# Linear layer with selected low-rank adapters, followed by a second product

A Trainium2 kernel in raw Bass, and a series of changes to it. Each change is traced through the code, then its result is given.

The first phase runs 100 `W` steps in 14 rounds of block multiplication: two rounds use the eight-product form, and twelve use the seven-product form, which forms sums of blocks first. A step fills four PSUM banks on the tensor engine, and its results are evicted block by block into `acc` and stored to `y0` in DRAM. The second phase takes eight groups of four batches: `LA` and `LB` blocks form the low-rank term, `yadd` adds it and the bias to `y0` rows, and `S` blocks multiply the sum by the second weights. Operands are split into a high and a low part, and finished splits are counted on `s_lo`. The task lists are sorted by estimated times, and explicit semaphore waits order the engines and the load queue.

## The inputs

The reference program's inputs, by name, type and shape:

~~~text
x: float32 [32, 128, 2048]
itok_B_1_7: int32 [32]
itok_B_1_14: int32 [32]
L0_cond_weight: float32 [2048, 2048]
L0_cond_bias: float32 [2048]
L0_cond_lora_a_weights: float32 [8, 16, 2048]
L0_cond_lora_b_weights: float32 [8, 2048, 16]
L0_cond_scaling_factors: float32 [8]
L1_cond_weight: float32 [16, 2048, 2048]
~~~

## The kernel

This version passes the check below. Parts that the changes do not touch are left out, as marked.

~~~python
from contextlib import ExitStack
import concourse.bass as bass
from concourse import mybir
F32 = mybir.dt.float32
F32R = mybir.dt.float32r
I32 = mybir.dt.int32
ALU = mybir.AluOpType
P = 128
NB = 32
T = 16
HT = 8
G = 4
NG = 2
NQ = 8
NA = 8
RANK = 16
NW = 16
C1 = 4
PART = (1, 0, 3, 2)
NU = 8
K = 7
NRAW = 8
NS = 6
NOST = 4
IDS = 5 * NB + 3
STEP = 2048.0
WARM = 12
MM = 0.2267
STEP_US = 48 * MM
LEAD = 13.0
X_ROLE = {"b11": (0, 0), "b12": (0, 1), "b21": (1, 0), "b22": (1, 1)}
W_ROLE = {"a11": (0, 0), "a12": (0, 1), "a21": (1, 0), "a22": (1, 1)}
X_PLAIN = (("x", 0, 0), ("x", 1, 0), ("x", 0, 0), ("t", 0), ("x", 1, 1), ("x", 1, 1), ("t", 1))
X_ADDED = {2: (0, 1), 3: (1, 1), 4: (0, 1), 6: (1, 0)}
X_SAVED = {2: 0, 3: 1}
W_PLAIN = (("w", 0, 0), ("w", 0, 1), ("s", 0), ("s", 1), ("s", 2), ("s", 3), ("w", 1, 1))
UNIT = (1, 0, -1, 0, 1, 0, 1)
SLOT = ({"X": 0, "Y": 1, "Q": 2, "Z": 1}, {"X": 2, "Y": 1, "Q": 0, "Z": 1})
TARGET = ("X", "Y", "Q", "X", "X", "Z", "X")
HOME = {"Y": (0, 0), "Z": (0, 1), "X": (1, 0), "Q": (1, 1)}
MADE_OF = ((1, 0), (1, 1), (0, 0), (0, 1))
MADE_AS = (2, 0, 1, 3)
MADE_FROM = 10.0
MADE_EVERY = 18.0
class Eight:
    t = ("b11", "b21", "b11", "b21", "b12", "b22", "b12", "b22")
    w = ("a11", "a12", "a21", "a22", "a11", "a12", "a21", "a22")
    blk = (None, 0, None, 2, None, 1, None, 3)
    new_t = (0, 1, 4, 5)
    fresh = (0, 2, 4, 6)
    turn = (0, 2, 4, 6)
    first = (1, 3, 5, 7)
    last = {0: 1, 2: 3, 1: 5, 3: 7}
    x_need = ("b11", "b21", "b12", "b22")
    x_done = (("b11", 0), ("b21", 1), ("b12", 4), ("b22", 5))
    w_need = ("a11", "a12", "a21", "a22")
    w_done = (("a11", 4), ("a12", 5), ("a21", 6), ("a22", 7))
class Seven:
    t = ("b11", "b21", "b11", "b11", "b12", "b22", "b21")
    w = ("a11", "a12", "a11", "a21", "a11", "a12", "a22")
    blk = (0, 0, 1, 3, 3, 1, 2)
# ... lines 62 to 65 left out
    last = {0: 1, 1: 5, 3: 4, 2: 6}
    x_need = ("b11", "b12", "b22", "b21")
    x_done = (("b11", 3), ("b12", 4), ("b22", 5), ("b21", 6))
    w_need = ("a21", "a22", "a11", "a12")
    w_done = (("a21", 3), ("a11", 4), ("a12", 5), ("a22", 6))
PLAIN = (0, 1)
FORM = [Eight if q in PLAIN else Seven for q in range(NG * K)]
STEPS = [(q, i) for q in range(NG * K) for i in range(len(FORM[q].t))]
NSTEP = len(STEPS)
BEGIN = [STEPS.index((q, 0)) for q in range(NG * K)]
MADE = [(role, h) for role in FORM[2].w_need for h in range(2)]
def last_step(q, blk):
    return BEGIN[q] + FORM[q].last[blk]
def evicts(s):
    q, i = STEPS[s]
    return FORM[q].blk[i] is not None
def place_steps():
    sets, x_slot, x_step, prior_ev, prior_x = [], [], [], [], []
    side = slot = 1
    for s, (q, i) in enumerate(STEPS):
# ... lines 86 to 96 left out
        else:
            x_slot.append(x_slot[s - 2])
            x_step.append(x_step[s - 2])
            prior_x.append(None)
    if sets[-1] == 0:
        sets = [1 - k for k in sets]
# ... lines 103 to 105 left out
SETS, X_SLOT, X_STEP, PRIOR_EV, PRIOR_X = place_steps()
def place_tiles(needs, dones):
    slots, freed = [dict(zip(needs[0], range(4)))], [{}]
    for q in range(1, NG * K):
        was = dones[q - 1]
        slots.append({role: slots[-1][old] for role, (old, _) in zip(needs[q], was)})
        freed.append({role: (old, BEGIN[q - 1] + i) for role, (old, i) in zip(needs[q], was)})
    return slots, freed
XS, X_FREED = place_tiles([f.x_need for f in FORM], [f.x_done for f in FORM])
WS, W_FREED = place_tiles([f.w_need for f in FORM], [f.w_done for f in FORM])
def plan_blocks():
    blocks = []
    for s in range(NSTEP):
        for ot in range(4):
            blocks.append(("W", s, ot))
            if (s, ot) == (NSTEP - 5, 3):
                blocks += [("LA", 0, 0), ("LA", 0, 1)]
            if s == NSTEP - 1 and ot in (0, 1):
                blocks += [("LB", 0, 4 * ot + i) for i in range(4)]
    late = {0: {(1, 1): [8, 9], (1, 2): [10], (2, 0): [11], (2, 1): [12], (3, 0): [13], (3, 1): [14], (4, 0): [15]},
            2: {(1, 2): [8], (2, 2): [9], (3, 2): [10], (4, 1): [11], (4, 2): [12], (5, 2): [13], (6, 2): [14],
                (7, 2): [15]}}
    for q in range(NQ):
        for kc in range(C1):
            for u in range(NU):
                for j in range(3):
                    blocks.append(("S", q, kc, u, j))
                    if q == kc == 0:
                        blocks += [("LB", 0, ot) for ot in late[0].get((u, j), [])]
                    if q + 1 == NQ:
                        continue
                    if kc == 0 and (u, j) in (((0, 2), (5, 2)) if q else ((2, 2), (6, 2))):
                        blocks.append(("LA", q + 1, u // 4))
                    if kc == 1 and j == 2:
                        blocks.append(("LB", q + 1, u))
                    if kc == 2:
                        blocks += [("LB", q + 1, ot) for ot in late[2].get((u, j), [])]
    return blocks
def cost_of(b):
    if b[0] == "S":
        return (12 if b[4] == 0 else 6) * MM
    return {"W": 12 * MM, "LA": 2.1, "LB": 0.24}[b[0]]
def program(nc, xt, x1, a0, w0, w1, bt, bias, ids, scal, eye, out):
    blocks = plan_blocks()
    at = {b: n for n, b in enumerate(blocks)}
    ts, te, now = [], [], 0.0
    for b in blocks:
        ts.append(now)
        now += cost_of(b)
        te.append(now)
    end1 = te[at["W", NSTEP - 1, 3]]
    def t_of(s):
        if s < 0:
            return s * STEP_US
        return ts[at["W", s, 0]] if s < NSTEP else end1 + (s - NSTEP) * STEP_US
    def ev_key(s, ot):
        return te[at["W", s, ot if s == NSTEP - 1 else 3]] + 0.4 + 0.1 * ot
    def made_key(p):
        return MADE_FROM + MADE_EVERY * p
    def s_slot(b):
        return (3 * b[3] + b[4]) % NS
    def yadd_key(q, ot):
        key = te[at["LB", q, ot]] + 0.3
        if q == 0 and ot >= HT:
            key = max(key, end1 + (7.4 if ot < 12 else 17.0) + 0.2 * ot)
        return key
    def first_free(n):
        if n < 4:
            return max(s for s in range(NSTEP) if X_SLOT[s] == n // 2)
        return max(w for w in range(2 * NSTEP) if w % 3 == n - 4) // 2
    splits = []
    for s, (q, i) in enumerate(STEPS):
        for h in range(2):
            key = t_of(s) + (24 * h - 48) * MM + (3.2 if FORM[q] is Seven and (i, h) == (4, 0) else 0.25)
            splits.append((key - (6.0 if s == 0 else 0.0), "W", (s, h)))
        if X_STEP[s] == s:
            for c in range(2):
                splits.append((t_of(s - 1) + 0.2 + 1.6 * c - (6.0 if s == 0 else 0.0), "T", (s, c)))
    weights = [b for b in blocks if b[0] == "S"]
    for n, b in enumerate(weights):
        if n >= NS:
            m = n - NS
            prior = weights[m + 1] if b[4] == 1 else weights[m]
            free = te[at[prior]]
        else:
            free = te[at["W", first_free(n), 3]]
        key = end1 + 0.2 + 1.5 * (n - 2) if 2 <= n < NS else free + 0.2
        splits.append((max(key, ts[at[b]] - LEAD), "S", b[1:]))
    for q in range(NQ):
        for b in range(G):
            for half in range(2):
                if q == 0 and half == 0:
                    key = te[at["LB", 0, 7]] + 3.2 + 1.2 * b
                elif q == 0:
                    for part in range(2):
                        key = yadd_key(0, 11 + 4 * part) + 1.0 + 1.0 * b
                        splits.append((key, "Y", (0, 1, b, part)))
                    continue
                else:
                    key = te[at["S", q - 1, C1 - 1, 7 if half else 3, 2]] + (1.0 if half else 0.5) + 4.0 * b
                splits.append((key, "Y", (q, half, b, 2)))
        for half in range(2):
            for pair in range(2):
                if q == 0:
                    key = t_of(NSTEP - 2) + 3.0 + pair if half == 0 else te[at["LB", 0, 7]] + 0.3 + 8.3 * pair
                elif half == 0:
                    key = ts[at["S", q - 1, 1, 0, 0]] - 10.0 + 4.0 * pair
                else:
                    key = te[at["LB", q, 7]] + 0.5 + 2.0 * pair
                splits.append((key, "BS", (q, half, pair)))
    splits.sort(key=lambda t: (t[0], t[1], t[2]))
    number = {(kind, *index): n for n, (_, kind, index) in enumerate(splits)}
    split_key = {(kind, *index): key for key, kind, index in splits}
    def lo_key(*what):
        return split_key[what] + 1.2
    loads = []
    for q in range(NG * K):
        n = q % K
        for role in X_ROLE:
            for c in range(2):
                if q == 0:
                    key = -30.0 + {"b11": 1.5, "b21": 6.0, "b12": 16.0, "b22": 18.0}[role] + 1.2 * c
                else:
                    key = lo_key("T", X_FREED[q][role][1], c) + 1.5
                loads.append((key, "x", (q, role, c)))
                if n in X_SAVED:
                    loads.append((key + 22.0, "xsave", (q, role, c)))
        for role in W_ROLE:
            for h in range(2):
                if q == 0:
                    key = -30.0 + {"a11": 1.0, "a12": 4.0, "a21": 10.0, "a22": 13.0}[role] + 1.2 * h
                else:
                    key = lo_key("W", W_FREED[q][role][1], h) + 1.5
                loads.append((key, "w", (q, role, h)))
    for p in range(8):
        for i in range(4):
            loads.append((made_key(p) - 12.0 + 0.1 * i, "made", (p, i)))
        for i, after in ((1, 3.0), (0, 6.0), (2, 9.0), (3, 12.0)):
            loads.append((made_key(p) + after, "keep", (p, i)))
    tile_no = [None] * NRAW
    free_at = []
    for role in ("a21", "a11", "a12", "a22"):
        for h in range(2):
            step = BEGIN[-1] + dict(FORM[-1].w_done)[role]
            free_at.append((WS[NG * K - 1][role] * 2 + h, lo_key("W", step, h) + 1.0, ("W", step, h)))
    free_at = {k: (key, what) for k, key, what in free_at}
# ... lines 252 to 316 left out
    for s, (q, i) in enumerate(STEPS):
        if evicts(s):
            for ot in range(4):
                (fast if q % K in (0, 2) and i in FORM[q].first else slow).append((ev_key(s, ot), s, ot))
    fast.sort()
    slow.sort()
    ev_no = {(s, ot): i + 1 for rows in (fast, slow) for i, (_, s, ot) in enumerate(rows)}
    by_copy = {(s, ot) for _, s, ot in fast}
    def out_no(q, kc, b):
        return (q * C1 + kc) * G + b
    for g in range(NG):
        for name, n in (("Y", 1), ("Z", 5), ("X", 6), ("Q", 4)):
            for blk in range(4):
                key = ev_key(last_step(K * g + n, blk), 3) + 1.2
                if name == "Q":
                    key = max(k for k, kind, index in sums if kind == "w" and index[:2] == (g, blk)) + 3.0
                if name == "Z":
                    key = t_of(BEGIN[K * g + 6]) + (3.0 + 5.0 * blk if g == 0 else 1.5 * (0, 2, 3, 1)[blk] - 7.0)
                loads.append((key, "store", (g, name, blk)))
    la_key = ev_key(last_step(NG * K - 2, 2), 3) + 6.0
    for q in range(NQ):
        if q == 0:
            loads += [(la_key + kh, "la", (0, kh)) for kh in range(2)]
            for b in range(G):
                loads.append((la_key + 2.0, "xs", (0, 0, b)))
                loads.append((t_of(BEGIN[-1]) - 3.0, "xs", (0, 1, b)))
                loads.append((t_of(BEGIN[-1] + 3) + 5.0, "y", (0, 0, 2, b)))
                loads.append((ev_key(NSTEP - 2, 3) + 7.0, "y", (0, 1, 0, b)))
                loads.append((ev_key(NSTEP - 1, 3) + 3.0, "y", (0, 1, 1, b)))
        else:
            begin = ts[at["S", q - 1, 0, 0, 0]]
            first = te[at["LA", q - 1, 0]] + 45.0 if q > 1 else te[at["LA", 0, 0]] + 6.0
            second = te[at["LA", q - 1, 1]] + 30.0 if q > 1 else te[at["LA", 0, 1]] + 6.0
            loads.append((first, "la", (q, 0)))
            loads.append((second, "la", (q, 1)))
            for b in range(G):
                if q > 1:
                    loads.append((ts[at["S", q - 2, 2, 0, 0]] + 2.0 + 10.0 * b, "xs", (q, 0, b)))
                    loads.append((te[at["LA", q, 0]] + 0.5 + 5.0 * b, "xs", (q, 1, b)))
                    loads.append((lo_key("Y", q - 1, 0, b, 2) + 1.0 + 4.0 * b, "y", (q, 0, 2, b)))
                else:
                    loads.append((second + 2.0, "xs", (q, 0, b)))
                    loads.append((te[at["LA", q, 0]] + 0.5, "xs", (q, 1, b)))
                    loads.append((begin + 24.0 + 3.0 * b, "y", (q, 0, 2, b)))
                loads.append((begin + 46.0 + 9.0 * b, "y", (q, 1, 2, b)))
        for kc in range(C1):
            for b in range(G):
                end = te[at["S", q, kc, NU - 1, max(0, b - 1)]]
                loads.append((end + 3.0, "out", (q, kc, b)))
    loads.append((1.0, "const", ()))
    loads.sort(key=lambda t: (t[0], t[1], t[2]))
    with ExitStack() as ctx:
        def sem(name):
            return ctx.enter_context(nc.semaphore(name))
        def sb(name, shape, dt=F32, where=ctx):
            return where.enter_context(nc.sbuf_tensor(name, shape, dt))
# ... lines 373 to 410 left out
        bank = [ctx.enter_context(nc.psum_tensor(f"acc{i}", [P, 512], F32)) for i in range(8)]
# ... lines 412 to 443 left out
        w_sums = nc.dram_tensor("w_sums", (4, 2, 2, 2, P, 1024), F32).ap()
        x_sums = nc.dram_tensor("x_sums", (NG, 2, 2, 2, 2, P, 1024), F32).ap()
        y0 = nc.dram_tensor("y0", (NB, 2, P, 1024), F32).ap()
# ... lines 447 to 457 left out
        def x_tile(q, role, c):
            return xb[:, XS[q][role], c, :]
        def w_tile(q, role, h):
            return wb[:, WS[q][role], h, :]
        def x_ready(eng, q, role, c):
            if (q, role) in added_no:
                eng.wait_ge(s_xa[XS[q][role]][c], added_no[q, role])
            else:
                eng.wait_ge(s_xb[XS[q][role]][c], 16 * (q + 1))
        def x_saved(eng, q, role, c):
            if (q, role) in saved_no:
                eng.wait_ge(s_xv[XS[q][role]][c], saved_no[q, role])
        def w_loaded(eng, q, role, h):
            eng.wait_ge(s_wb[WS[q][role]][h], 16 * (q + 1))
        def w_ready(eng, q, role, h):
            if ("unit", q, role, h) in pool_no:
                eng.wait_ge(s_pool, pool_no["unit", q, role, h])
            else:
                w_loaded(eng, q, role, h)
        def ev_done(eng, s, ot):
            eng.wait_ge(s_copy if (s, ot) in by_copy else s_ev, ev_no[s, ot])
        def blk_view(slot, blk):
            return acc[:, slot, blk, :].rearrange("p (b m) -> p b m", b=G)
        def tile_view(slot, blk, ot):
            return blk_view(slot, blk)[:, :, P * ot:P * ot + P]
        def made_tile(p, i):
            c = (4 * (p % 2) + i) * 1024
            return acc[:, 2].rearrange("p k n -> p (k n)")[:, c:c + 1024]
        def made_loaded(eng, p, i):
            eng.wait_ge(s_ml[p % 2][i], 16 * (p // 2 + 1))
        def made_kept(eng, p, i):
            eng.wait_ge(s_mv[p % 2][i], 16 * (p // 2 + 1))
        def bank_at(s, ot):
            return bank[4 * SETS[s] + ot]
        def by_batch(t):
            return t[:].rearrange("p (b n) -> p b n", b=G)
        def lb_bank(q, ot):
            if ot < 8:
                return ot % 4
            return 4 + (ot % 4 if q else ot % 3)
        def la_bank(q):
            return bank[7] if q else bank[3]
        def acca_of(q, b):
            return la_bank(q)[32 * b:32 * b + 32, P * b:P * b + P]
        def s_bank(kc, b):
            return bank[4 * (kc % 2) + b]
        def x_half(q, kh, b):
            return ystage[:, 1, b, :] if (q, kh) == (0, 1) else xst[:, b, :]
        def load_order(eng, what, q):
            top = (NB, NW, NA, 2)[what]
            lo, hi = (G * q, G * q + G) if what < 3 else (q, q + 1)
            _, values = nc.values_load_multi_w_load_instructions(
                order_i[0:1, what, lo:hi], engines=[eng.engine], min_val=0, max_val=top - 1)
            return values
        def load_flags(eng, what, top):
            _, values = nc.values_load_multi_w_load_instructions(
                order_i[0:1, what, 0:NQ], engines=[eng.engine], min_val=0, max_val=top)
            return values
# ... lines 516 to 568 left out
        def _(eng):
            registers = {}
            def order(what, q):
                if (what, q) not in registers:
                    registers.pop((what, q - 3), None)
                    registers[what, q] = load_order(eng, what, q)
                return registers[what, q]
            def load_x(q, role, c):
                g, n = q // K, q % K
                slot = XS[q][role]
                if q:
                    was, s = X_FREED[q][role]
                    eng.wait_ge(s_lo, number["T", s, c] + 1)
                    x_saved(eng, q - 1, was, c)
                k, j = X_ROLE[role]
# ... lines 584 to 592 left out
            def save_x(q, role, c):
                k, j = X_ROLE[role]
                x_ready(eng, q, role, c)
                eng.dma_start(x_sums[q // K, X_SAVED[q % K], k, j, c], x_tile(q, role, c))\
                    .then_inc(s_xv[XS[q][role]][c], 16)
            def load_w(q, role, h):
                n = q % K
                if q:
                    eng.wait_ge(s_lo, number["W", W_FREED[q][role][1], h] + 1)
                o, k = W_ROLE[role]
                what = W_PLAIN[n]
# ... lines 604 to 610 left out
            def load_made(p, i):
                role, h = MADE[p]
                o, k = W_ROLE[role]
                if p >= 2:
                    made_kept(eng, p - 2, i)
                    eng.wait_ge(s_pool, pool_no["m4", p - 2])
                big_o, big_k = MADE_OF[i]
                eng.dma_start(made_tile(p, i), w0[2 * big_o + o, 2 * big_k + k, h]).then_inc(s_ml[p % 2][i], 16)
            def keep_made(p, i):
                role, h = MADE[p]
                o, k = W_ROLE[role]
                eng.wait_ge(s_pool, pool_no[("m2", "m1", "m3", "m4")[i], p])
                eng.dma_start(w_sums[MADE_AS[i], o, k, h], made_tile(p, i)).then_inc(s_mv[p % 2][i], 16)
            def store_y0(g, name, blk):
# ... lines 625 to 635 left out
                eng.dma_start(dst, blk_view(slot, blk)).then_inc(s_y0[slot][blk], 16)
            def y0_stored(slot, blks=range(4)):
                for blk in blks:
                    eng.wait_ge(s_y0[slot][blk], 64 if slot == 1 else 32)
            def load_raw(what):
                k, user = raw_of[what], raw_prior[what]
                eng.wait_ge(s_lo, number[user] + 1)
                if what[0] == "BS":
                    _, q, half, two = what
# ... lines 645 to 656 left out
            for key, kind, index in loads:
                if kind in ("raw", "la", "xs", "y") and not ordered:
                    ordered = True
                    eng.wait_ge(s_order, 4)
                if kind == "x":
                    if index[:2] != (0, "b11"):
                        load_x(*index)
                elif kind == "xsave":
# ... lines 665 to 669 left out
                elif kind == "keep":
                    keep_made(*index)
                elif kind == "store":
                    store_y0(*index)
                elif kind == "raw":
                    load_raw(index)
                elif kind == "la":
                    q, kh = index
                    if q == 0:
                        y0_stored(1)
                    else:
                        eng.wait_ge(s_mm, at["LA", q - 1, kh] + 1)
                    for b in range(G):
                        src = a0[bass.ds(order(2, q)[b], 1), b % 2, kh].rearrange("a p n -> (a p) n")
                        eng.dma_start(la_s[:, kh, b, :], src).then_inc(s_la[kh], 16)
                elif kind == "xs":
                    q, kh, b = index
                    if (q, kh, b) == (0, 1, 0):
                        y0_stored(0, (2, 3))
                    elif kh and q:
                        eng.wait_ge(s_mm, at["LA", q, 0] + 1)
                    elif q:
                        eng.wait_ge(s_mm, at["LA", q - 1, 1] + 1)
                    src = xt[bass.ds(order(0, q)[b], 1), kh].rearrange("a p n -> (a p) n")
                    eng.dma_start(x_half(q, kh, b), src).then_inc(s_xs[kh], 16)
                elif kind == "y":
                    q, half, part, b = index
                    cols = slice(0, 1024) if part == 2 else slice(512 * part, 512 * part + 512)
                    if q:
                        for p in (0, 1) if (q, half) == (1, 1) else (2,):
                            eng.wait_ge(s_lo, number["Y", q - 1, half, b, p] + 1)
                    elif b == 0 and half == 0:
                        y0_stored(0)
                    elif b == 0:
                        if part == 0:
                            eng.wait_ge(s_mm, at["LA", 0, 1] + 1)
                        y0_stored(2, (2 * part, 2 * part + 1))
                    done = s_ys[2 if part == 1 else half]
                    src = y0[bass.ds(order(0, q)[b], 1), half].rearrange("a p n -> (a p) n")
                    eng.dma_start(ystage[:, half, b, cols], src[:, cols]).then_inc(done, 16)
# ... lines 710 to 722 left out
        def _(eng):
# ... lines 724 to 726 left out
            def beside(eng, s):
                if s in before_ev:
                    eng.wait_ge(*before_ev[s])
                eng.wait_ge(s_mm, at["W", s, 3] + 1)
            for key, kind, index in adds:
# ... lines 732 to 751 left out
                elif kind == "s2":
                    q, h = index
                    beside(eng, BEGIN[q] - 1 + h)
                    eng.wait_ge(s_lo, number["W", BEGIN[q], h] + 1)
                    eng.wait_ge(s_pool, pool_no["s1", q, h])
                    s1, a11 = w_tile(q, "a21", h), w_tile(q, "a11", h)
                    ins = eng.tensor_tensor(a11, s1, a11, ALU.subtract)
                elif kind == "s4":
                    q, h = index
                    beside(eng, BEGIN[q] + 1)
                    eng.wait_ge(s_lo, number["W", BEGIN[q] + 1, h] + 1)
                    eng.wait_ge(s_pool, pool_no["s2", q, h])
                    s2, a12 = w_tile(q, "a11", h), w_tile(q, "a12", h)
                    ins = eng.tensor_tensor(a12, a12, s2, ALU.subtract)
                elif kind == "s3":
                    q, h = index
                    beside(eng, BEGIN[q] + 2)
                    eng.wait_ge(s_lo, number["W", BEGIN[q] + 2, h] + 1)
                    eng.wait_ge(s_pool, pool_no["s4", q, h])
                    s2, a22 = w_tile(q, "a11", h), w_tile(q, "a22", h)
# ... lines 772 to 800 left out
        def _(eng):
            for c in range(2):
                eng.dma_start(x_tile(0, "b11", c), x1[0, 0, 0, c]).then_inc(s_xb[0][c], 16)
            eng.wait_ge(s_ones, 1)
            eng.copy(tiny[:, 1:2], tiny[:, 0:1])
            for key, what, n, index in scalar_tasks:
# ... lines 807 to 847 left out
                elif kind == "Y":
                    q, half, b, part = index
                    last_ot = HT * half + (3 if part == 0 else 7)
                    eng.wait_ge(s_ya, T * q + last_ot + 1)
                    if q:
                        eng.wait_ge(s_mm, at["S", q - 1, C1 - 1, 7 if half else 3, 2] + 1)
# ... lines 854 to 856 left out
                    else:
                        eng.wait_ge(s_lo, number["T", NSTEP - 1, 1] + 1)
                elif kind == "BS":
                    q, half, two = index
                    if half:
                        eng.wait_ge(s_mm, at["LB", q, 7] + 1)
                    elif q:
                        eng.wait_ge(s_mm, at["LB", q - 1, 15] + 1)
                    else:
                        for blk in range(4):
# ... lines 867 to 888 left out
        def _(eng):
# ... lines 890 to 899 left out
            eng.wait_ge(s_key, 4)
            eng.tensor_scalar(odd_i, odd_i, 1, None, ALU.bitwise_and).then_inc(s_key, 1)
            eng.wait_ge(s_key, 5)
            eng.scalar_tensor_tensor(out=pair, in0=odd_i, scalar=STEP, in1=after,
# ... lines 904 to 910 left out
            eng.wait_ge(s_key, 8)
            eng.tensor_scalar(put, places, rank[:, 0:1], None, ALU.is_equal).then_inc(s_key, 1)
            eng.tensor_copy(wide, id7_col.to_broadcast([NB, P])).then_inc(s_key, 1)
            for key, what, n, index in vector_tasks:
# ... lines 915 to 938 left out
                if what in ("t1", "t2", "t3", "t4"):
# ... lines 940 to 946 left out
                    elif what == "t2":
                        eng.wait_ge(s_lo, number["T", BEGIN[q], c] + 1)
                        eng.wait_ge(s_sum, sum_no["t3", q, c])
                        x_saved(eng, q, "b11", c)
                        ins = eng.tensor_tensor(b11, b11, b12, ALU.add)
                    elif what == "t4":
                        eng.wait_ge(s_lo, number["T", BEGIN[q] + 1, c] + 1)
                        eng.wait_ge(s_sum, sum_no["t2", q, c])
                        x_saved(eng, q, "b21", c)
                        ins = eng.tensor_tensor(b21, b21, b11, ALU.subtract)
                    else:
                        eng.wait_ge(s_lo, number["T", BEGIN[q] + 2, c] + 1)
                        eng.wait_ge(s_sum, sum_no["t4", q, c])
                        ins = eng.tensor_tensor(b11, b22, b11, ALU.subtract)
# ... lines 961 to 977 left out
                if what == "low":
                    q, = index
                    eng.wait_ge(s_mm, at["LA", q, 1] + 1)
                    if q:
                        eng.wait_ge(s_mm, at["LB", q - 1, T - 1] + 1)
                    for b in range(G):
                        rows, cols = slice(32 * b, 32 * b + 32), slice(P * b, P * b + P)
# ... lines 985 to 996 left out
                if what == "yadd":
                    q, ot = index
                    eng.wait_ge(s_mm, at["LB", q, ot] + 1)
                    half = ot // HT
                    if q == 0 and ot >= 12:
# ... lines 1002 to 1005 left out
                    eng.scalar_tensor_tensor(out=v, in0=by_batch(bank[lb_bank(q, ot)]), scalar=bias_s[:, ot:ot + 1],
                                             in1=v, op0=ALU.add, op1=ALU.add).then_inc(s_ya, 1)
                    continue
                if what == "ev":
# ... lines 1010 to 1043 left out
                if kind == "BS":
                    _, two = index[1:]
                    src = raw[0:2 * RANK, raw_of[(kind,) + index], :]
                    eng.tensor_tensor(bs[64:96, two, :], src, bs[0:32, two, :], ALU.subtract).then_inc(s_lo, 1)
                    continue
                src, hi, lo = split_views(kind, index)
                eng.tensor_tensor(lo, src, hi, ALU.subtract).then_inc(s_lo, 1)
        @block.tensor
        def _(eng):
# ... lines 1053 to 1062 left out
            for blk in blocks:
                if blk[0] == "W":
# ... lines 1065 to 1072 left out
                    if blk == ("W", 1, 2):
                        eng.wait_ge(s_order, 2)
                    if blk == ("W", NSTEP - 8, 0):
                        eng.wait_ge(s_order, 4)
                        differ = load_flags(eng, 3, 1)
                    q, i = STEPS[s]
                    if ot == 0 and X_STEP[s] == s:
                        for c in range(2):
                            eng.wait_ge(s_lo, number["T", s, c] + 1)
                    if ot % 2 == 0:
                        eng.wait_ge(s_lo, number["W", s, ot // 2] + 1)
                    if PRIOR_EV[s] is not None:
                        ev_done(eng, PRIOR_EV[s], ot)
                    if (s, ot) == (NSTEP - 4, 3):
                        eng.wait_ge(s_low, 2)
                    k, c = (2 * s + ot // 2) % 3, ot % 2
                    dst = bank_at(s, ot)[:]
                    fresh = i in FORM[q].fresh
                    for kt in range(4):
                        col = 512 * c + P * ((kt - c) % 4)
                        wh, wl = ws1[:, k, 0, col:col + P], ws1[:, k, 1, col:col + P]
# ... lines 1094 to 1098 left out
                elif blk[0] == "LA":
                    _, q, kh = blk
                    eng.wait_ge(s_la[kh], 16 * G * (q + 1))
                    eng.wait_ge(s_xs[kh], 16 * G * (q + 1))
                    if q == 0 and kh == 0:
                        ev_done(eng, NSTEP - 6, 3)
                        eng.wait_ge(s_mask, 3)
                    elif q == 1 and kh == 0:
                        ev_done(eng, NSTEP - 1, 3)
                    elif kh == 0:
                        eng.wait_ge(s_ev1, out_no(q - 2, 3, 3) + 1)
                    for t in range(HT):
                        for b in range(G):
                            ins = eng.matmul(acca_of(q, b), la_s[:, kh, b, 32 * t:32 * t + 32],
                                             x_half(q, kh, b)[:, P * t:P * t + P],
                                             start=(kh == 0 and t == 0), stop=(kh == 1 and t == HT - 1),
                                             tile_position=(0, 32 * b), skip_group_check=True)
                    ins.then_inc(s_mm, 1)
                elif blk[0] == "LB":
                    _, q, ot = blk
                    half = ot // HT
                    dst = bank[lb_bank(q, ot)]
                    if ot == 0:
                        eng.wait_ge(s_low, 2 * q + 2)
                    if ot % HT == 0:
                        eng.wait_ge(s_lo, max(number["BS", q, half, two] for two in range(2)) + 1)
                    earlier = [o for o in range(HT * half, ot) if lb_bank(q, o) == lb_bank(q, ot)]
                    if earlier:
                        eng.wait_ge(s_ya, T * q + earlier[-1] + 1)
                    elif q == 0:
                        ev_done(eng, NSTEP - 1 if half else NSTEP - 2, lb_bank(q, ot) % 4)
                    else:
                        eng.wait_ge(s_ev1, out_no(q - 1, half, ot % 4) + 1)
                    for two in range(2):
                        cols = slice(2 * P * two, 2 * P * two + 2 * P)
                        ins = eng.matmul(dst[:, cols], bs[0:96, two, P * (ot % HT):P * (ot % HT) + P],
                                         lows[0:96, cols], start=True, stop=True, skip_group_check=True)
                    ins.then_inc(s_mm, 1)
                else:
                    _, q, kc, u, j = blk
                    lanes = ((0, 1), (2,), (3,))[j]
                    if u == 0:
                        for b in lanes:
                            if kc == 0:
                                if q:
                                    eng.wait_ge(s_ev1, out_no(q - 1, 2, b) + 1)
                                else:
                                    eng.wait_ge(s_ya, 4 + b + 1)
                            elif kc == 1:
                                if b == 3 and q + 1 < NQ:
                                    eng.wait_ge(s_low, 2 * q + 4)
                                elif q:
                                    eng.wait_ge(s_ev1, out_no(q - 1, 3, b) + 1)
                                else:
                                    eng.wait_ge(s_ya, T)
                            elif q + 1 < NQ:
                                eng.wait_ge(s_ya, T * (q + 1) + (4 if kc == 2 else 12) + b + 1)
                            else:
                                eng.wait_ge(s_ev1, out_no(q, kc - 2, b) + 1)
                    if kc == 0 and u in (0, 4):
                        for b in lanes:
                            part = 0 if q == 0 and u else 2
                            eng.wait_ge(s_lo, number["Y", q, u // 4, b, part] + 1)
                    if q == kc == 0 and u == 6:
                        for b in lanes:
                            eng.wait_ge(s_lo, number["Y", 0, 1, b, 1] + 1)
                    eng.wait_ge(s_lo, number[blk] + 1)
                    n = s_slot(blk)
                    for s2 in range(2):
                        unit = (2 * u + s2 + HT) % T
                        wh, wl = (ws2[:, n, w, 512 * s2:512 * s2 + 512] for w in range(2))
                        if j == 2:
                            slot = differ[q] + (n - 1)
                            wh, wl = (ws2[:, bass.ds(slot, 1), w, 512 * s2:512 * s2 + 512]
                                      .rearrange("p a n -> p (a n)") for w in range(2))
# ... lines 1174 to 1181 left out
def kernel(x, itok_B_1_7, itok_B_1_14, L0_cond_weight, L0_cond_bias, L0_cond_lora_a_weights,
# ... lines 1183 to 1198 left out
    arrays = {
# ... lines 1200 to 1207 left out
        "ids": c(np.hstack([np.tile(id14, (NB, 1)), id14[:, None], np.tile(at, (NB, 1)), at[:, None],
                            np.asarray(itok_B_1_7)[:, None], at[:, None] < at, STEP * (at[:, None] > at),
                            np.tile(places, (NB, 1))]).astype(np.int32)),
        "scal": c(np.broadcast_to(np.concatenate([np.asarray(L0_cond_scaling_factors), np.arange(NA)])
                                  .astype(np.float32), (P, 2 * NA))),
        "eye": np.tile(np.eye(P, dtype=np.float32), (1, 2)),
    }
    nc = bacc.Bacc("TRN2", target_bir_lowering=False, num_devices=1, dynamic_dma_scratch_size=1024)
    aps = {name: nc.dram_tensor(name, a.shape, mybir.dt.from_np(a.dtype), kind="ExternalInput").ap()
           for name, a in arrays.items()}
    o = nc.dram_tensor("out", (NB, P, T * P), F32, kind="ExternalOutput").ap()
# ... lines 1219 to 1222 left out
~~~

## The check

Each version is built for the chip and then run in the instruction-level simulator with its race detector on. The run must end, and the outputs must be finite and agree with the reference within bounds. A version can fail by a data race (a PSUM bank conflict among them), a semaphore race, a deadlock, NaN or inf, wrong values, a read of memory that it has not written, or a refusal by the build. The simulator fills memory that was never written with NaN and refuses most reads of bytes that still belong to an earlier tile.

## Change 1, to the kernel above

This one passes the check and is taken as given; some later changes start from it.

~~~diff
--- before.py
+++ after.py
@@ -42,6 +42,7 @@
 MADE_AS = (2, 0, 1, 3)
 MADE_FROM = 10.0
 MADE_EVERY = 18.0
+XS_AHEAD = 6.0
 class Eight:
     t = ("b11", "b21", "b11", "b21", "b12", "b22", "b12", "b22")
     w = ("a11", "a12", "a21", "a22", "a11", "a12", "a21", "a22")
@@ -338,7 +339,7 @@
         if q == 0:
             loads += [(la_key + kh, "la", (0, kh)) for kh in range(2)]
             for b in range(G):
-                loads.append((la_key + 2.0, "xs", (0, 0, b)))
+                loads.append((la_key - XS_AHEAD, "xs", (0, 0, b)))
                 loads.append((t_of(BEGIN[-1]) - 3.0, "xs", (0, 1, b)))
                 loads.append((t_of(BEGIN[-1] + 3) + 5.0, "y", (0, 0, 2, b)))
                 loads.append((ev_key(NSTEP - 2, 3) + 7.0, "y", (0, 1, 0, b)))
@@ -676,7 +677,7 @@
                 elif kind == "la":
                     q, kh = index
                     if q == 0:
-                        y0_stored(1)
+                        y0_stored(1, (2,))
                     else:
                         eng.wait_ge(s_mm, at["LA", q - 1, kh] + 1)
                     for b in range(G):
~~~

## Change 2, to the kernel above

~~~diff
--- before.py
+++ after.py
@@ -207,7 +207,7 @@
         for half in range(2):
             for pair in range(2):
                 if q == 0:
-                    key = t_of(NSTEP - 2) + 3.0 + pair if half == 0 else te[at["LB", 0, 7]] + 0.3 + 8.3 * pair
+                    key = t_of(NSTEP - 2) + 3.0 + pair if half == 0 else te[at["LB", 0, 7]] + 5.0 + 3.6 * pair
                 elif half == 0:
                     key = ts[at["S", q - 1, 1, 0, 0]] - 10.0 + 4.0 * pair
                 else:
~~~

For `q == 0`, the sort key of the first second-half `BS` split moves later, among the `Y` splits, while the second pair's key stays where it was. Two things are to be checked: whether the renumbered splits keep `s_lo` waits and the engines' task order free of a cycle, and whether each `raw` tile is reloaded only after its new `raw_prior` user has finished.

The moved split now sits at `te[at["LB", 0, 7]] + 5.0`. Between +0.3 and +5.0 stand only the `Y` splits of `b == 0` (+3.2) and `b == 1` (+4.4). Two `W` blocks, 5.44 long, follow `LB` 7, so this window closes 0.44 before `end1`. The `S` keys lie past `end1`, or for the first two possibly 10 or more before it. The split therefore trades places with two `Y` splits. These need `s_ya` at 8 and the last `T` split. `W` of step 99 already needs that `T` split, and `LB` 7 needs `s_ya` at 4. What is new in front is `yadd` 4 to 7, fed by `LB` 4 to 7 and by rows that `yadd` 3 already used. None of it waits for the second-half `BS`. `LB` 8 takes the `max` over both pairs, and pair 1 stays at +8.6.

`load_raw` waits for `number[user] + 1`, and `number` enumerates the newly sorted list. Each split adds one to `s_lo` from the in-order vector queue, so a reload's wait counts its user wherever that user now stands. `S` and `BS` splits keep their mutual order.

Verdict: it passes the check.

Result: the version passed the check.

## Change 3, to the kernel above

~~~diff
--- before.py
+++ after.py
@@ -686,6 +686,8 @@
                     q, kh, b = index
                     if (q, kh, b) == (0, 1, 0):
                         y0_stored(0, (2, 3))
+                    elif (q, kh, b) == (0, 0, 0):
+                        y0_stored(1, (0, 1))
                     elif kh and q:
                         eng.wait_ge(s_mm, at["LA", q, 0] + 1)
                     elif q:
~~~

Before the `xs` load `(0, 0, 0)`, the load queue gains a wait for the slot 1 stores of blocks 0 and 1. Two things are to be checked: whether all the stores that bring `s_y0[1][0]` and `s_y0[1][1]` to 64 are issued ahead of that wait, and whether the new `elif` leaves every other `xs` load its own wait.

`y0_stored(1, (0, 1))` asks for 64 on `s_y0[1][0]` and `s_y0[1][1]`. `SLOT` gives slot 1 to "Y" and "Z" for both values of `g`, so each block receives four stores of 16, which is 64. All are entries of the same sorted `loads`. The last, "Z" of `g == 1`, have keys `t_of(93) - 7.0` for block 0 and `t_of(93) - 4.0` for block 1. The new wait stands at `la_key + 2.0`, which is `t_of(93)` plus 8.7. Ahead of it, at `la_key` and `la_key + 1.0`, the same queue passes the two `la` loads, whose `y0_stored(1)` asks for 64 on all four blocks. Both counts are therefore complete when the queue arrives, and the wait cannot block.

The triple `(0, 0, 0)` has `q == 0` and `kh == 0`, so `elif kh and q:` and `elif q:` were false for it and it had no wait to lose. `(0, 1, 0)` is taken by the `if` above. Every other triple fails the new test and reaches its old branch. Only two satisfied waits are added.

Verdict: it passes the check.

Result: the version passed the check.

## Change 4, on top of change 1

~~~diff
--- before.py
+++ after.py
@@ -121,8 +121,8 @@
             blocks.append(("W", s, ot))
             if (s, ot) == (NSTEP - 5, 3):
                 blocks += [("LA", 0, 0), ("LA", 0, 1)]
-            if s == NSTEP - 1 and ot in (0, 1):
-                blocks += [("LB", 0, 4 * ot + i) for i in range(4)]
+            if s in (NSTEP - 3, NSTEP - 2) and ot == 2:
+                blocks += [("LB", 0, 4 * (s - NSTEP + 3) + i) for i in range(4)]
     late = {0: {(1, 1): [8, 9], (1, 2): [10], (2, 0): [11], (2, 1): [12], (3, 0): [13], (3, 1): [14], (4, 0): [15]},
             2: {(1, 2): [8], (2, 2): [9], (3, 2): [10], (4, 1): [11], (4, 2): [12], (5, 2): [13], (6, 2): [14],
                 (7, 2): [15]}}
@@ -195,12 +195,13 @@
     for q in range(NQ):
         for b in range(G):
             for half in range(2):
-                if q == 0 and half == 0:
-                    key = te[at["LB", 0, 7]] + 3.2 + 1.2 * b
-                elif q == 0:
+                if q == 0:
                     for part in range(2):
-                        key = yadd_key(0, 11 + 4 * part) + 1.0 + 1.0 * b
-                        splits.append((key, "Y", (0, 1, b, part)))
+                        if half == 0:
+                            key = (te[at["LB", 0, 7]] + 3.4 if part else t_of(NSTEP - 2) + 4.0) + 0.7 * b
+                        else:
+                            key = yadd_key(0, 11 + 4 * part) + 1.0 + 1.0 * b
+                        splits.append((key, "Y", (0, half, b, part)))
                     continue
                 else:
                     key = te[at["S", q - 1, C1 - 1, 7 if half else 3, 2]] + (1.0 if half else 0.5) + 4.0 * b
@@ -208,7 +209,7 @@
         for half in range(2):
             for pair in range(2):
                 if q == 0:
-                    key = t_of(NSTEP - 2) + 3.0 + pair if half == 0 else te[at["LB", 0, 7]] + 0.3 + 8.3 * pair
+                    key = t_of(NSTEP - 4) + 6.0 + pair if half == 0 else t_of(NSTEP - 1) + 4.0 + 3.0 * pair
                 elif half == 0:
                     key = ts[at["S", q - 1, 1, 0, 0]] - 10.0 + 4.0 * pair
                 else:
@@ -494,7 +495,7 @@
             return t[:].rearrange("p (b n) -> p b n", b=G)
         def lb_bank(q, ot):
             if ot < 8:
-                return ot % 4
+                return ot % 4 if q else ot
             return 4 + (ot % 4 if q else ot % 3)
         def la_bank(q):
             return bank[7] if q else bank[3]
@@ -687,6 +688,8 @@
                     q, kh, b = index
                     if (q, kh, b) == (0, 1, 0):
                         y0_stored(0, (2, 3))
+                    elif (q, kh, b) == (0, 0, 0):
+                        y0_stored(1, (0, 1))
                     elif kh and q:
                         eng.wait_ge(s_mm, at["LA", q, 0] + 1)
                     elif q:
@@ -697,7 +700,7 @@
                     q, half, part, b = index
                     cols = slice(0, 1024) if part == 2 else slice(512 * part, 512 * part + 512)
                     if q:
-                        for p in (0, 1) if (q, half) == (1, 1) else (2,):
+                        for p in (0, 1) if q == 1 else (2,):
                             eng.wait_ge(s_lo, number["Y", q - 1, half, b, p] + 1)
                     elif b == 0 and half == 0:
                         y0_stored(0)
@@ -1082,7 +1085,9 @@
                             eng.wait_ge(s_lo, number["T", s, c] + 1)
                     if ot % 2 == 0:
                         eng.wait_ge(s_lo, number["W", s, ot // 2] + 1)
-                    if PRIOR_EV[s] is not None:
+                    if s >= NSTEP - 2:
+                        eng.wait_ge(s_ya, 4 * (s - NSTEP + 2) + ot + 1)
+                    elif PRIOR_EV[s] is not None:
                         ev_done(eng, PRIOR_EV[s], ot)
                     if (s, ot) == (NSTEP - 4, 3):
                         eng.wait_ge(s_low, 2)
@@ -1127,7 +1132,7 @@
                     if earlier:
                         eng.wait_ge(s_ya, T * q + earlier[-1] + 1)
                     elif q == 0:
-                        ev_done(eng, NSTEP - 1 if half else NSTEP - 2, lb_bank(q, ot) % 4)
+                        ev_done(eng, NSTEP - (1 if half else 3 if ot >= 4 else 4), lb_bank(q, ot) % 4)
                     else:
                         eng.wait_ge(s_ev1, out_no(q - 1, half, ot % 4) + 1)
                     for two in range(2):
@@ -1144,7 +1149,7 @@
                                 if q:
                                     eng.wait_ge(s_ev1, out_no(q - 1, 2, b) + 1)
                                 else:
-                                    eng.wait_ge(s_ya, 4 + b + 1)
+                                    ev_done(eng, NSTEP - 2, b)
                             elif kc == 1:
                                 if b == 3 and q + 1 < NQ:
                                     eng.wait_ge(s_low, 2 * q + 4)
@@ -1158,11 +1163,11 @@
                                 eng.wait_ge(s_ev1, out_no(q, kc - 2, b) + 1)
                     if kc == 0 and u in (0, 4):
                         for b in lanes:
-                            part = 0 if q == 0 and u else 2
+                            part = 2 if q else 0
                             eng.wait_ge(s_lo, number["Y", q, u // 4, b, part] + 1)
-                    if q == kc == 0 and u == 6:
+                    if q == kc == 0 and u in (2, 6):
                         for b in lanes:
-                            eng.wait_ge(s_lo, number["Y", 0, 1, b, 1] + 1)
+                            eng.wait_ge(s_lo, number["Y", 0, u // 4, b, 1] + 1)
                     eng.wait_ge(s_lo, number[blk] + 1)
                     n = s_slot(blk)
                     for s2 in range(2):
~~~

The first eight `LB` blocks move into steps `NSTEP - 3` and `NSTEP - 2`, across eight banks, with earlier `BS` splits, half-0 `Y` splits in two parts, and changed waits. Two things are to be checked: whether each bank's `ev_done` and `s_ya` waits order its matmuls and readers, and whether the part-0 `Y` split's destination is free when `s_ya` reaches 4 and the `T` split is done.

`LB` 0 to 3 write banks 0 to 3 after `ev_done` of step 96, and `LB` 4 to 7 write banks 4 to 7 after `ev_done` of step 97. Steps 98 and 99 wait for `s_ya` at `ot + 1` and `ot + 5`, so `yadd` has read each bank first. Every access is ordered, but an evicted bank may still be needed. `Seven.blk` names block 2 once, at `i == 6`, which is step 99, and that step forms a single product, of tiles `a22` and `b21`. Block 2 is a sum of two products of sub-blocks, so the remaining terms must already be in the bank: step 99 adds to what step 97 left in banks 4 to 7.

`LB` 4 to 7 run between them with `start=True` over all 512 columns. By the PSUM page of the Trainium skill this clears the written bits and overwrites. The second matmul's `start=True` clears the bits of the whole bank, so step 99 then overwrites columns 0 to 255 with its product alone and adds its product to a low-rank result in columns 256 to 511. What step 97 left is lost in both.

At the second place, `s_ya` at 4 covers the part-0 source, and the last `T` split, keyed `t_of(98) + 1.8`, precedes `t_of(98) + 4.0`. Without any race, block 2 is evicted with wrong contents and reaches the output.

Verdict: it gives wrong values.

Result: the version gave wrong values.

~~~text
output 0 (32, 128, 2048): relative error 5.900e-01 (under 2e-2 is asked for); farthest at (19, 109, 1855): 19.499570846557617 for -1.1379663944244385
~~~

## Change 5, on top of change 1

This one passes the check and is taken as given; later changes start from it.

~~~diff
--- before.py
+++ after.py
@@ -208,7 +208,7 @@
         for half in range(2):
             for pair in range(2):
                 if q == 0:
-                    key = t_of(NSTEP - 2) + 3.0 + pair if half == 0 else te[at["LB", 0, 7]] + 0.3 + 8.3 * pair
+                    key = t_of(NSTEP - 2) + 3.0 + pair if half == 0 else te[at["LB", 0, 7]] + 5.0 + 3.6 * pair
                 elif half == 0:
                     key = ts[at["S", q - 1, 1, 0, 0]] - 10.0 + 4.0 * pair
                 else:
@@ -687,6 +687,8 @@
                     q, kh, b = index
                     if (q, kh, b) == (0, 1, 0):
                         y0_stored(0, (2, 3))
+                    elif (q, kh, b) == (0, 0, 0):
+                        y0_stored(1, (0, 1))
                     elif kh and q:
                         eng.wait_ge(s_mm, at["LA", q, 0] + 1)
                     elif q:
~~~

## Change 6, on top of change 5

~~~diff
--- before.py
+++ after.py
@@ -494,7 +494,7 @@
             return t[:].rearrange("p (b n) -> p b n", b=G)
         def lb_bank(q, ot):
             if ot < 8:
-                return ot % 4
+                return ot % 4 if q else ot
             return 4 + (ot % 4 if q else ot % 3)
         def la_bank(q):
             return bank[7] if q else bank[3]
~~~

For `q == 0`, `lb_bank` now gives the first eight `LB` blocks banks 0 to 7 in place of banks 0 to 3 twice. Two things are to be checked: whether the `ev_done` wait of `LB` blocks 4 to 7 covers the last results held in their banks, and whether `W` blocks of step `NSTEP - 1` write a bank only after `yadd` has read it.

In `blocks`, `W` of step 99 with `ot == 0` comes first, then `LB` 0 to 3, then `ot == 1`, then `LB` 4 to 7. `place_steps` turns the last set to 1, so `bank_at(99, 0)` is bank 4. `LB` 4 now also takes bank 4. Its `earlier` list is empty, since no lower block uses that bank, so it waits for `ev_done(eng, NSTEP - 2, 0)`. Round 13 has `q % K == 6`, so its evictions are in `slow` and count on `s_ev`. `ev_key(99, 0)` lies 2.72 behind `ev_key(98, 0)`, with `ot` 1 to 3 of step 98 between them, so its number is four higher. The wait is met with the vector engine's read of bank 4 for step 99 still open. `LB` 4 then writes that bank on partitions 0 to 127. The PSUM page of the Trainium skill makes this a collision, reads included.

The second place is also broken: `W` blocks 2 and 3 of step 99 follow `LB` 6 and 7 into banks 6 and 7, and wait through `PRIOR_EV` for an eviction, never for `s_ya`. They come after `LB` 4 in `blocks`, so bank 4 is met first.

Verdict: it fails with a data race.

Result: the version failed with a data race.

~~~text
PsumBankConflict: PSUM bank conflict (core 0): PE WRITE(acc4) and the earlier DVE READ(acc4) both use PSUM bank 4, partitions 0-31, and nothing orders them: the earlier instruction is DVE instruction #845 and engine PE is only synchronized with DVE instructions through #843. Two engines may not access one 2048-byte PSUM bank within the same 32-partition quadrant at the same time, reads included and whether or not their bytes overlap (here partitions 0-127 on DVE and 0-127 on PE): the bank is one single-ported RAM per partition and the hardware does not arbitrate. On trn2 the NEFF runs to completion and NRT reports TRAINIUM_NC_ERROR_TYPE_PSUM_COLLISION (NRT_EXEC_COMPLETED_WITH_ERR, code 1004), a colliding read can return corrupted data and a colliding Activation or DVE write is mostly dropped; measured for every pairing of a PE write, an Activation read or write and a DVE read or write in one block, clean across quadrants and across banks. Order the two with a semaphore wait, or put them on different banks. (neuron-cc's scheduler fences such pairs, in a pass concourse does not run; Tile serializes the accesses to each PSUM bank.)
[cut]
~~~
